# A change to a kernel

A Trainium2 kernel in raw Bass. Each change is traced through the code before it is run; then its result is given, and at the end why.

## The kernel

This version passes the check below. Parts that the changes do not touch are left out, as marked.

~~~python
from contextlib import ExitStack, contextmanager
import concourse.bass as bass
from concourse import mybir
F32 = mybir.dt.float32
I32 = mybir.dt.int32
BF16 = mybir.dt.bfloat16
ALU = mybir.AluOpType
ACT = mybir.ActivationFunctionType
AX_X = mybir.AxisListType.X
P = 128
CH = 7
GT = 14
OH = 8
WIN = 448
DG = 16
BG = 4
RW = 256
HALO = 48
MAXIN = 40
# ... lines 20 to 25 stand in the diff
SCALED = 4
HOTS = 3
LN_EPS = 1e-05
BN_EPS = 1e-05
class Chain:
    def __init__(self, eng, sem):
        self.eng, self.sem, self.n, self.steps = eng, sem, 0, 0
    def __call__(self, ins):
        ins.then_inc(self.sem, 1)
# ... lines 35 to 37 left out
    def loop(self, count, steps):
        base, before = self.n, self.steps
        with self.eng.Fori(0, count) as i:
            self.n = i * steps + base
            yield i
            assert self.steps - before == steps, (self.steps - before, steps)
        self.n = base + steps * count
def gnn_ffn(nc, x, src, dst, edge_weight, g_W1, g_b1, g_W2, g_b2, g_gamma, g_beta,
            gate_w, gate_b, e_W1, e_b1, e_W2, e_b2, out):
    N, D = x.shape
    E = src.shape[0]
    NX, _, H = e_W1.shape
    KC = D // P
    HC = H // P
    NT = -(-N // P)
    TAIL = N - (NT - 1) * P
    NP = NT * P
    NCH = NT // CH
    ET = -(-E // (P * 2 * GT)) * 2 * GT
    NG = ET // GT
# ... lines 58 to 63 left out
    FT = (2 * N + NX * (P - 1)) // P
    assert NT == NCH * CH and NP == NW * WIN and EFULL == RB - 1 and ET % (2 * OH) == 0 and KC == 2
    NB = DG // BG
    DT = DG * GT
    DR = DT * P // RW
    BW = BG * P
    CELLS = NB * NP * BW
    UNITS = NB * NT
    PACE = GT * P * N // E
    GG = NG - DG
    assert NG % (2 * DQ) == 0 and DQ * GT * P <= 2 * GT * D + 2 * GT * P + ASLOTS * BG * P
    RH = HALO + RW + HALO
    HW = RW // 2
    assert HW == P
    assert NB * BG == DG and DR * RW == DT * P and DR <= P and UNITS % ASLOTS == 0 and GG % 2 == 0
    assert CELLS + DT * P < 2 ** 24 and MAXIN % 8 == 0 and MAXIN < HALO
# ... lines 80 to 82 left out
    with ExitStack() as ctx:
        def sb(name, cols, dt=F32):
            return ctx.enter_context(nc.sbuf_tensor(name, [P, cols], dt))
        def sem(name):
            return ctx.enter_context(nc.semaphore(name))
        X = sb("X", NT * D)
        ACC = sb("ACC", KC * NP)
        arena = sb("arena", NX * (KC * H + HC * D))
        acc = ACC[:, :].rearrange("p (c n) -> p c n", c=KC)
        edge_row = [arena[:, n * EC:(n + 1) * EC] for n in range(8)]
# ... lines 93 to 96 left out
        G = arena[:, 0:at]
        S = arena[:, at:at + 2 * GT * P]
        eqw = arena[:, at:at + 8 * RW]
        wsum = arena[:, at + 8 * RW:at + 9 * RW]
        cell, hop = [arena[:, at + (9 + n) * RW:at + (9 + n) * RW + DT] for n in range(2)]
        assert 11 * RW <= 2 * GT * P
        at += 2 * GT * P
        A_in = arena[:, at:at + ASLOTS * BW]
# ... lines 105 to 110 stand in the diff
        cell_at, spare_at = [arena[:, rows_at + n * DT:rows_at + (n + 1) * DT] for n in range(2)]
        assert rows_at + 2 * DT <= NX * (KC * H + HC * D)
        LO = arena[:, at:at + 2 * OH * P]
        at += 2 * OH * P
        HI = arena[:, at:at + 2 * OH * NT]
        w1s = arena[:, 0:4 * KC * H]
        w2e = arena[:, NX * KC * H:NX * (KC * H + HC * D)]
        at = 0
# ... lines 119 to 123 left out
        lob = arena[:, 0:DQ * GT * P].bitcast(BF16)
# ... lines 125 to 139 left out
        assert at <= KC * NP
# ... lines 141 to 148 left out
        T8 = NT * NX
# ... lines 150 to 173 left out
        bad, bad2, flag_i = sb("bad", 4), sb("bad2", 4), sb("flag_i", 4, I32)
# ... lines 175 to 178 left out
        ident, before, ones, not_pad = [sb(n, P) for n in ("ident", "before", "ones", "not_pad")]
        zeros = sb("zeros", D)
        turns = sb("turns", 4)
        tmp = sb("tmp", 2 * D)
        rank8, place, spare = sb("rank8", NX), sb("place", 1), sb("spare", 1)
        iota7 = tmp[:, 0:CH * P // 2].bitcast(BF16)
        tile_at = sb("tile_at", FT)
        W1g, W2g = sb("W1g", KC * D), sb("W2g", KC * D)
        gw = sb("gw", KC * NX)
        b1g, b2g, gam, bet = [sb(n, D) for n in ("b1g", "b2g", "gam", "bet")]
        gb = sb("gb", NX)
        b2e = sb("b2e", NX * D)
        b1e = sb("b1e", NX * HC)
        deg, dinv, mask, rstd, nmr, sc, nb = [sb(n, NT) for n in ("deg", "dinv", "mask", "rstd", "nmr", "sc", "nb")]
        stats, mv = sb("stats", CH * 6), sb("mv", NT * 2)
        ln = sb("ln", 2 * D)
        mean_b, scale_b = sb("mean_b", D), sb("scale_b", D)
        b1rows, sd_b = ln, ln[:, 0:D]
        z_sum, sq_sum = tmp[:, 0:D], tmp[:, D:2 * D]
# ... lines 198 to 202 left out
        cap, capx, endx = sb("cap", NX), sb("capx", NX), sb("endx", NX)
        cap_i = sb("cap_i", NX, I32)
        wab, wcol = sb("wab", 4), sb("wcol", 4)
        dscr = sb("dscr", 1)
        psum = ctx.enter_context(nc.psum_tensor("psum", [P, 8, 512], F32))
        def bank(b, cols, n=1):
            return psum[:, b:b + n, :].rearrange("p b f -> p (b f)")[:, 0:cols]
        ld_edges, ld_const, ld_exp = sem("ld_edges"), sem("ld_const"), sem("ld_exp")
        ld_x = [sem(f"ld_x{n}") for n in range(NCH)]
# ... lines 212 to 216 left out
        dstT_set, base_bc, bad_set, bad_sum, flag_set = [sem(n) for n in ("dstT_set", "base_bc", "bad_set", "bad_sum", "flag_set")]
        b1_turned = sem("b1_turned")
        oh_free, hi_ready, deg_done = sem("oh_free"), sem("hi_ready"), sem("deg_done")
        var_set, sd_set, sc_set = sem("var_set"), sem("sd_set"), sem("sc_set")
        lob_ready, deg_summed, deg_spread, deg_turned = [sem(n) for n in ("lob_ready", "deg_summed", "deg_spread", "deg_turned")]
        moments_set, y_ready, y0_act, y0_dve = [sem(n) for n in ("moments_set", "y_ready", "y0_act", "y0_dve")]
        self_turned, self_added = sem("self_turned"), sem("self_added")
        ld_rows, cells_at = sem("ld_rows"), sem("cells_at")
# ... lines 225 to 231 stand in the diff
        gathered = [sem(f"gathered{n}") for n in range(GT)]
        s_ready, summed, added, agg_done = sem("s_ready"), sem("summed"), sem("added"), sem("agg_done")
        gen_staged, gen_turn, gen_gathered = sem("gen_staged"), sem("gen_turn"), sem("gen_gathered")
        sem_gen_chain, fast_chain = sem("gen_chain"), sem("fast_chain")
        gen_s, gen_summed, gen_added = sem("gen_s"), sem("gen_summed"), sem("gen_added")
        lin_done, lin_used = sem("lin_done"), sem("lin_used")
        src_ready = sem("src_ready")
        z_added = sem("z_added")
        sum_done, sq_ready, sq_used = sem("sum_done"), sem("sq_ready"), sem("sq_used")
        first_mean, shift_set, bn_set = sem("first_mean"), sem("shift_set"), sem("bn_set")
# ... lines 242 to 252 left out
            sem(n) for n in ("slots_set", "row_weights", "yb_ready")]
        may_add = sem("may_add")
        added_out = [sem(f"added_out{n}") for n in range(4)]
        xs_in = [sem(f"xs_in{n}") for n in range(XSLOTS // 2)]
        w1_in = [sem(f"w1_in{n}") for n in range(4)]
        f_turned, f_copied, h_done, h_act, o_done, ys_ready = [sem(n) for n in ("f_turned", "f_copied", "h_done", "h_act", "o_done", "ys_ready")]
        LOADS = 9
        ROW_LOADS = 8
# ... lines 261 to 275 stand in the diff
        def finished(g):
            return NT if g == NG else max(0, min(NT, (PACE * g - SLACK) // P))
        def blocks_under(t):
            g = next(g for g in range(NG + 1) if finished(g) > t)
            under = [d for d in range(min(g, DG)) if PACE * d + SLACK + P > P * t]
            return under[-1] // BG + 1 if under else 0
        def finish_of(layer):
            plan = units_of(layer)
            ends = [next((k for k, (n, m) in enumerate(plan) if n + m >= (b + 1) * NT), GG - 1) for b in range(NB)]
            ends = [-1 if (b + 1) * NT <= BEFORE[layer] else e for b, e in enumerate(ends)]
            free = []
            for t in range(NT):
                g = next(g for g in range(NG + 1) if finished(g) > t)
                blocks = NB if layer == 0 else blocks_under(t)
                free.append(max(g - DG + 1, ends[blocks - 1] + 1 if blocks else 0, 0))
# ... lines 291 to 297 stand in the diff
                while n < NT and len(mine) < most and free[order[n]] <= k:
                    mine.append(n)
                    n += 1
                groups.append(mine)
            return order, groups, list(range(n, NT))
        FINISH = [finish_of(layer) for layer in range(2)]
        SLOT_CH = [(NCH + 1) // 2, NCH // 2]
        FFN_TURNS = (FT - 2) // XSLOTS
        Y_DVE = 4
# ... lines 307 to 309 left out
        def by_eights(eng, step):
            for j in range(XSLOTS):
                step(j, j)
            with eng.Fori(1, FFN_TURNS) as i:
# ... lines 314 to 330 left out
        with nc.Block() as block:
            @block.sync
            def _(sp):
# ... lines 334 to 352 left out
                def load_x():
                    for c in range(NCH):
                        if c < NCH - 1:
                            sp.dma_start(tile3(X[:, c * CH * D:(c + 1) * CH * D]), rows_of(x, c)).then_inc(ld_x[c], 16)
                        else:
                            t0 = (NT - 1) * D
                            sp.dma_start(tile3(X[:, c * CH * D:t0], CH - 1), rows_of(x, c, CH - 1)).then_inc(ld_x[c], 16)
                            sp.dma_start(X[0:TAIL, t0:t0 + D], x[(NT - 1) * P:N, :]).then_inc(ld_x[c], 16)
                for b in range(NB):
                    if b == 1:
                        load_x()
                    sp.dma_start(pairs[b * NP * BW:(b + 1) * NP * BW, :].rearrange("(p r c) o -> p r (c o)", p=P, c=D),
                                 zeros[:, :].unsqueeze(1).broadcast_to([P, NP * BW // (P * D), D])).then_inc(filled[b], 16)
                sp.dma_start(rows_x[NP:NP + P, 0:D], zeros[:, :]).then_inc(spare_zeroed, 16)
                sp.dma_start(rows_x[NP:NP + P, D:DX], zeros[:, 0:DX - D]).then_inc(spare_zeroed, 16)
                sp.wait_ge(flag_set, 1)
                general = sp.value_load(flag_i[0:1, 0:1], min_val=0, max_val=1)
                def load_early():
                    for q in range(BEFORE[0] // ASLOTS):
                        n = q * ASLOTS
                        if n % NT == 0:
                            sp.wait_ge(paired[n // NT], 16 * BG * GT)
                        if q >= 3:
                            sp.wait_ge(dense_used, (q - 2) * ASLOTS)
                        sp.dma_start(early_at[region(q)].rearrange("p (u c) -> p u c", c=BW),
                                     pairs[n * P * BW:(n + ASLOTS) * P * BW, :].rearrange("(u p c) o -> p u (c o)", p=P, c=BW)
# ... lines 379 to 389 stand in the diff
                for c in range(NCH):
                    sp.wait_ge(y0_dve, Y_DVE * (c + 1))
                    sp.wait_ge(y0_act, (CH - Y_DVE) * (c + 1))
                    sp.dma_start(rows_of(y_tab[0], c), tile3(X[:, c * CH * D:(c + 1) * CH * D])).then_inc(y_stored[c % 2], 16)
                with sp.If(general == 0):
                    load_early()
                    load_pairs(0)
                for c in range(NCH):
                    sp.wait_ge(y_ready, CH * (c + 1))
                    sp.dma_start(rows_of(y_tab[1], c), tile3(X[:, c * CH * D:(c + 1) * CH * D])).then_inc(y_stored[c % 2], 16)
                with sp.If(general == 0):
                    load_pairs(1)
                    sp.wait_ge(dense_used, 2 * UNITS)
                sp.wait_ge(self_turned, 2 * NT)
                for n in range(2):
                    sp.wait_ge(y_stored[n], 32 * SLOT_CH[n])
                load_x()
                sp.dma_start(X[TAIL:P, (NT - 1) * D:NT * D], zeros[TAIL:P, :]).then_inc(ld_x[NCH - 1], 16)
                sp.wait_ge(agg_done, 2)
                for e in range(NX):
                    sp.dma_start(w2e[:, e * HC * D:(e + 1) * HC * D].rearrange("p (c d) -> p c d", c=HC),
                                 e_W2[e].rearrange("(c p) d -> p c d", p=P)).then_inc(ld_exp, 16)
                for c in range(NCH):
                    sp.wait_ge(lb_used, c + 1)
                    if c < NCH - 1:
                        sp.dma_start(rows_of(out, c), tile3(X[:, c * CH * D:(c + 1) * CH * D])).then_inc(total_set, 16)
                    else:
                        t0 = (NT - 1) * D
                        sp.dma_start(rows_of(out, c, CH - 1), tile3(X[:, c * CH * D:t0], CH - 1)).then_inc(total_set, 16)
                        sp.dma_start(out[(NT - 1) * P:N, :], X[0:TAIL, t0:t0 + D]).then_inc(total_set, 16)
                for c in range(NCH):
# ... lines 421 to 424 left out
                def first_weights(n):
                    e = sp.value_load(texp_i[0:1, n:n + 1], min_val=0, max_val=NX - 1)
                    if n >= 4:
                        sp.wait_ge(h_done, n - 3)
                    sp.dma_start(w1s[:, n % 4 * KC * H:(n % 4 + 1) * KC * H].rearrange("p (c h) -> p c h", c=KC),
# ... lines 430 to 438 left out
            def _(pool):
# ... lines 440 to 463 left out
                def take_turn(sem_turn, n, at=0):
                    pool.wait_ge(sem_turn, n)
                    g.tensor_tensor(turns[:, at:at + 1], zeros[:, 0:1], zeros[:, 1:2], ALU.add).then_inc(sem_turn, 1)
# ... lines 467 to 469 left out
                general = pool.value_load(flag_i[0:1, 0:1], min_val=0, max_val=1)
# ... lines 471 to 481 left out
                for layer in range(2):
                    for n in range(2):
                        pool.wait_ge(y_stored[n], 16 * SLOT_CH[n] * (layer + 1))
                    with pool.If(general == 0):
                        for k in range(GG):
                            if k >= 2:
                                pool.wait_ge(summed, GG * layer + k - 1)
                            elif layer == 0:
                                pool.wait_ge(dense_used, BEFORE[0] - (2 - k) * ASLOTS)
                            for j in range(GT):
                                n, t = k % 2 * GT + j, (DG + k) * GT + j
                                pool.indirect_dma_start(
                                    G[:, n * D:(n + 1) * D], None, y_tab[layer],
                                    bass.IndirectOffsetOnAxis(srcT[:, t:t + 1], 0)).then_inc(gathered[n // 2], 16)
# ... lines 496 to 537 left out
                for n in range(2):
                    pool.wait_ge(xn_stored[n], 16 * SLOT_CH[n])
                pool.wait_ge(spare_zeroed, 32)
                pool.wait_ge(total_set, 16 * (NCH + 1))
# ... lines 542 to 548 left out
                def scatter_add(n):
                    u = n % 4
                    pool.wait_ge(ys_ready, n + 1)
                    if n >= 4:
                        other = pool.value_load(gate_i[0:1, n:n + 1], min_val=0, max_val=16)
# ... lines 554 to 569 left out
            def _(act):
# ... lines 571 to 581 left out
                act.dma_start(b1rows[0:NX * HC, 0:P],
                              e_b1.rearrange("e (c p) -> (e c) p", p=P)).then_inc(ld_const, 16)
                for c in range(NCH):
                    act.wait_ge(ld_x[c], 32 if c == NCH - 1 else 16)
                    tiles = range(CH * c, CH * (c + 1))
                    for t in tiles:
                        chain(a.activation(tmp[:, 0:D], X[:, t * D:(t + 1) * D], ACT.Identity, scale=-1.0 / D,
                                           accum_out=nmean[:, t:t + 1]))
                    for t in tiles:
                        chain(a.activation(tmp[:, 0:D], X[:, t * D:(t + 1) * D], ACT.Square, bias=nmean[:, t:t + 1],
                                           accum_out=ssq[:, t:t + 1]))
                a.activation(tmp[:, D:D + 1], tmp[:, 0:1], ACT.Identity).then_inc(moments_set, 1)
                act.wait_ge(var_set, 1)
                a.activation(rstd[:, :], rstd[:, :], ACT.Sqrt).then_inc(sd_set, 1)
                act.wait_ge(var_set, 2)
                a.activation(deg[:, :], deg[:, :], ACT.Sqrt).then_inc(sd_set, 1)
                act.wait_ge(sc_set, 1)
                for c in range(NCH):
                    for j in range(Y_DVE, CH):
# ... lines 601 to 621 stand in the diff
                        act.wait_ge(lb_used, c - 1)
                    for j in range(CH):
                        q = c * CH + j
                        a.activation(slot(c % 2 * CH + j), X[:, q * D:(q + 1) * D], ACT.Identity,
                                     bias=nmr[:, q:q + 1], scale=rstd[:, q:q + 1]).then_inc(ln_ready, 1)
                def copy_turned(c):
                    for j in range(CH):
                        q = c * CH + j
                        act.wait_ge(n_turned, q + 1)
                        a.activation(acc[:, :, q * P:(q + 1) * P], turned(j).rearrange("p (c n) -> p c n", c=KC),
                                     ACT.Copy).then_inc(n_copied, 1)
# ... lines 633 to 637 left out
                for c in range(NCH):
# ... lines 639 to 644 left out
                    for q in range(c * CH, (c + 1) * CH):
                        a.activation(acc[:, :, q * P:(q + 1) * P],
                                     X[:, q * D:(q + 1) * D].rearrange("p (c n) -> p c n", c=KC), ACT.Identity,
                                     bias=nmr[:, q:q + 1], scale=rstd[:, q:q + 1]).then_inc(n_ready, 1)
                    if c + 2 < NCH:
# ... lines 650 to 652 left out
                def expert_rows(c):
                    if c >= 2:
                        act.wait_ge(xn_stored[c % 2], 16 * (c // 2))
                    for j in range(CH):
                        n, t = (c % 2) * CH + j, CH * c + j
                        a.activation(XN[:, n * DX:n * DX + D], X[:, t * D:(t + 1) * D], ACT.Identity,
                                     bias=nmr[:, t:t + 1], scale=rstd[:, t:t + 1]).then_inc(xn_ready, 1)
                def places(c):
                    _, at, node = hot_parts(c)
                    act.wait_ge(hot_at, c + 1)
                    a.activation(node[:, :, 0], at.rearrange("p n t -> p t n"), ACT.Copy,
                                 scale=place[:, 0:1]).then_inc(hot_place, 1)
                for c in range(NCH - 2):
                    expert_rows(c)
                for c in range(2 * NCH):
                    places(c)
                    if c in (2, 5):
                        expert_rows(NCH - 2 + c // 3)
                def gelu(j, slot):
                    e = act.value_load(texp_i[0:1, bass.ds(j, 1)], min_val=0, max_val=NX - 1)
# ... lines 673 to 680 left out
                def ffn_step(j, u):
# ... lines 682 to 689 left out
                    a.activation(ys[:, y * D:(y + 1) * D], yb[:, (u % 2) * D:(u % 2 + 1) * D], ACT.Copy,
                                 scale=wcol[:, y:y + 1]).then_inc(ys_ready, 1)
# ... lines 692 to 695 left out
            def _(dve):
# ... lines 697 to 702 left out
                v.memset(X[:, (NT - 1) * D:NT * D], 0.0).then_inc(pads_set, 1)
                v.memset(zeros[:, :], 0.0).then_inc(pads_set, 1)
# ... lines 705 to 727 left out
                seen, first = int_f[0:DR, 0:RH], int_f[0:DR, RH:2 * RH]
# ... lines 729 to 748 left out
                v.tensor_copy(flag_i[:, 0:1], bad[:, 0:1]).then_inc(flag_set, 1)
# ... lines 750 to 816 left out
                general = dve.value_load(flag_i[0:1, 0:1], min_val=0, max_val=1)
# ... lines 818 to 870 left out
                v.tensor_tensor(nb[:, :], nmr[:, :], dinv[:, :], ALU.mult).then_inc(sc_set, 1)
                dve.wait_ge(sc_set, 1)
                for c in range(NCH):
                    for j in range(Y_DVE):
                        t = CH * c + j
                        v.tensor_scalar(X[:, t * D:(t + 1) * D], X[:, t * D:(t + 1) * D], sc[:, t:t + 1],
                                        nb[:, t:t + 1], ALU.mult, ALU.add).then_inc(y0_dve, 1)
# ... lines 878 to 881 left out
                def finish(layer, i):
# ... lines 883 to 885 left out
                    if layer == 0:
                        if i >= 2:
                            dve.wait_ge(y_ready, i - 1)
                        v.scalar_tensor_tensor(out=tmp[:, (i % 2) * D:(i % 2 + 1) * D], in0=bank(4 + n % 2, D),
                                               scalar=dinv[:, t:t + 1], in1=b1g[:, :],
                                               op0=ALU.mult, op1=ALU.add).then_inc(lin_used, 1)
                        if i >= TURN_LAG:
                            take_self(1, i - TURN_LAG, FINISH[0][0][i - TURN_LAG], 6)
                    else:
                        shifted = b2g[:, :] if i == 0 else b2_shifted[:, :]
                        v.scalar_tensor_tensor(out=out_rows, in0=bank(4 + n % 2, D).rearrange("p (c n) -> p c n", c=KC),
                                               scalar=dinv[:, t:t + 1],
                                               in1=shifted.rearrange("p (c n) -> p c n", c=KC),
                                               op0=ALU.mult, op1=ALU.add).then_inc(lin_used, 1)
                        if i:
                            dve.wait_ge(lin_used, n + 1)
# ... lines 902 to 905 left out
                def add_square(i):
                    dve.wait_ge(sq_ready, i + 1)
                    sq = ln[:, (i % 2) * D:(i % 2 + 1) * D]
                    if i == 0:
                        v.tensor_copy(sq_sum, sq).then_inc(sq_used, 1)
                    else:
                        dve.wait_ge(sq_used, i)
                        v.tensor_tensor(sq_sum, sq_sum, sq, ALU.add).then_inc(sq_used, 1)
                def set_shift(chain):
                    t = FINISH[1][0][0]
                    rows = acc[:, :, t * P:(t + 1) * P]
# ... lines 917 to 921 left out
                    v.tensor_copy(dscr[:, :], zeros[:, 0:1]).then_inc(shift_set, 1)
                def finish_rest(layer, first, chain):
                    for i in range(first, NT):
# ... lines 925 to 927 left out
                    if layer == 0:
                        for i in range(NT - TURN_LAG, NT):
                            take_self(1, i, FINISH[0][0][i], 6)
                    else:
                        add_square(NT - 1)
                def aggregate(layer):
                    if layer == 0:
                        for n in range(SETS):
                            dve.wait_ge(self_turned, min(4 * n + 4, NT))
                            for t in range(4 * n, min(4 * n + 4, NT), 2):
                                m = min(2, NT - t)
                                v.tensor_copy(acc[:, :, t * P:(t + m) * P].rearrange("p c (t n) -> p c t n", n=P),
# ... lines 940 to 942 left out
                    with dve.If(general == 0):
                        def build(k):
                            for j in range(GT):
                                n, t = k % 2 * GT + j, (DG + k) * GT + j
                                v.tensor_scalar(S[:, n * P:(n + 1) * P], iota[:, 0:P], dst_rel[:, t:t + 1],
                                                wT[:, t:t + 1], ALU.is_equal, ALU.mult).then_inc(s_ready, 1)
                        def base_of(k):
                            return dve.value_load(base_i[0:1, k:k + 1], min_val=0, max_val=NP - P)
                        def add_block(b):
                            for k in range(BG):
                                n = DG * layer + b * BG + k
                                at = base_of(b * BG + k)
                                if k == 0:
                                    dve.wait_ge(dense_used, UNITS * layer + (b + 1) * NT)
                                dve.wait_ge(added, GG * layer + so_far[0])
# ... lines 958 to 963 stand in the diff
                            dve.wait_ge(summed, GG * layer + k + 1)
                            dve.wait_ge(added, GG * layer + k)
                            dve.wait_ge(dense_added, DG * layer + so_far[1])
                            a = acc[:, :, bass.ds(at, P)]
                            v.tensor_tensor(a, a, psum[:, 2 * (k % 2):2 * (k % 2) + 2, 0:P], ALU.add).then_inc(added, 1)
                            so_far[0] += 1
                        so_far = [0, 0]
                        blocks = 0
                        build(0)
                        for k, (first_unit, units) in enumerate(units_of(layer)):
                            while blocks < NB and (blocks + 1) * NT <= first_unit:
                                add_block(blocks)
                                blocks += 1
                            if k + 1 < GG:
                                build(k + 1)
                            while blocks < NB and (blocks + 1) * NT <= first_unit + units:
                                add_block(blocks)
                                blocks += 1
                            if layer == 1 and k and 0 in FINISH[1][1][k - 1]:
                                set_shift(chain_fast)
                            for i in FINISH[layer][1][k]:
                                finish(layer, i)
                            add_group(k)
                        dve.wait_ge(added, GG * (layer + 1))
                        v.memset(dscr[:, :], 0.0).then_inc(agg_done, 1)
                        finish_rest(layer, NT - len(FINISH[layer][2]), chain_fast)
                    with dve.Else():
                        with gen_chain.loop(ET, 1) as i:
                            v.tensor_copy(gstg[:, 0:1], srcT[:, bass.ds(i, 1)]).then_inc(gen_staged, 1)
                            gen_chain(v.tensor_scalar(dcol[:, :], offs[:, :], dstT[:, bass.ds(i, 1)], None, ALU.add))
                            for w in range(NW):
# ... lines 995 to 998 left out
                                a = acc[:, :, w * WIN:(w + 1) * WIN]
                                v.tensor_tensor(a, a, psum[:, 0:2, 0:WIN], ALU.add).then_inc(gen_added, 1)
# ... lines 1001 to 1011 left out
                v.tensor_copy(dscr[:, :], zeros[:, 0:1]).then_inc(var_set, 1)
# ... lines 1013 to 1081 left out
                v.tensor_copy(dscr[:, :], zeros[:, 0:1]).then_inc(choice_set, 1)
# ... lines 1083 to 1101 left out
                v.tensor_copy(dscr[:, :], zeros[:, 0:1]).then_inc(choice_set, 1)
# ... lines 1103 to 1146 left out
                def take_in(j, u):
                    static = isinstance(j, int)
# ... lines 1149 to 1161 left out
                def ffn_step(j, u):
                    static = isinstance(j, int)
# ... lines 1164 to 1175 left out
            def _(pe):
# ... lines 1177 to 1193 left out
                general = pe.value_load(flag_i[0:1, 0:1], min_val=0, max_val=1)
# ... lines 1195 to 1201 left out
                m.transpose(bank(6, NX * HC), b1rows[0:NX * HC, 0:P], ident[0:NX * HC, 0:NX * HC]).then_inc(b1_turned, 1)
                with pe.If(general == 0):
# ... lines 1204 to 1216 left out
                    m.transpose(bank(1, P)[0:2 * NG, :], tile_f[:, :], ident[:, :]).then_inc(deg_turned, 1)
# ... lines 1218 to 1220 left out
                with pe.Else():
                    m.matmul(bank(7, NT), ident[:, :], zeros[:, 0:NT], start=True, stop=False, skip_group_check=True)
                    with pe.Fori(0, ET // (2 * OH)) as i:
                        for h in range(2):
                            for j in range(OH):
                                n = h * OH + j
                                pe.wait_ge(hi_ready, i * (2 * OH) + (n + 1))
                                ins = m.matmul(bank(7, NT), LO[:, n * P:(n + 1) * P], HI[:, n * NT:(n + 1) * NT],
                                               start=False, stop=False, skip_group_check=True)
                            ins.then_inc(oh_free, 1)
                    m.matmul(bank(7, NT), ident[:, :], zeros[:, 0:NT], start=False, stop=True,
                             skip_group_check=True).then_inc(deg_done, 1)
                def turn_self(layer, n, t, b):
                    pe.wait_ge(y_ready, n + 1)
                    if n >= 2:
                        pe.wait_ge(self_added, NT * layer + n - 1)
                    for k in range(KC):
                        ins = m.transpose(bank(b + n % 2, D)[:, k * P:(k + 1) * P],
                                          X[:, t * D + k * P:t * D + (k + 1) * P], ident[:, :])
                    ins.then_inc(self_turned, 1)
                def linear(layer, i):
                    t, n, W = FINISH[layer][0][i], NT * layer + i, (W1g, W2g)[layer]
                    if n >= 2:
                        pe.wait_ge(lin_used, n - 1)
                    if layer == 1 and i == 1:
                        pe.wait_ge(shift_set, 1)
                    for k in range(KC):
                        ins = m.matmul(bank(4 + n % 2, D), acc[:, k, t * P:(t + 1) * P], W[:, k * D:(k + 1) * D],
                                       start=(k == 0), stop=(k == KC - 1))
                    ins.then_inc(lin_done, 1)
                    if layer == 0 and i >= TURN_LAG:
                        turn_self(1, i - TURN_LAG, FINISH[0][0][i - TURN_LAG], 6)
                def mean_of_first():
                    t = FINISH[1][0][0]
                    pe.wait_ge(lin_used, NT + 1)
                    m.matmul(bank(4 + (NT + 1) % 2, D).rearrange("p (c n) -> p c n", c=KC), ones[:, :],
                             acc[:, :, t * P:(t + 1) * P], start=True, stop=True).then_inc(first_mean, 1)
                def linear_rest(layer, first):
                    for i in range(first, NT):
                        if layer == 1 and i == 1:
                            mean_of_first()
                        linear(layer, i)
                    if layer == 0:
                        for i in range(NT - TURN_LAG, NT):
                            turn_self(1, i, FINISH[0][0][i], 6)
                def aggregate(layer):
                    pe.wait_ge(sc_set, 1)
                    def turn_set(n):
                        if n >= 3:
                            pe.wait_ge(self_added, 4 * (n - 2))
                        for t in range(4 * n, min(4 * n + 4, NT)):
                            c, j = divmod(t, CH)
                            pe.wait_ge(y0_dve, Y_DVE * c + min(j + 1, Y_DVE))
                            pe.wait_ge(y0_act, (CH - Y_DVE) * c + max(j + 1 - Y_DVE, 0))
                            for k in range(KC):
                                ins = m.transpose(bank(t // 2 % 6, 2 * D)[:, t % 2 * D + k * P:t % 2 * D + (k + 1) * P],
                                                  X[:, t * D + k * P:t * D + (k + 1) * P], ident[:, :])
                        ins.then_inc(self_turned, min(4, NT - 4 * n))
# ... lines 1279 to 1295 stand in the diff
                            sets, batches = 3, BEFORE[0] // ASLOTS
                            for q in range(batches):
                                pe.wait_ge(early_in[region(q)], q // 3 * 16 + 16)
                                for u in range(ASLOTS):
                                    ins = unit(q * ASLOTS + u, early_at[region(q)][:, u * BW:(u + 1) * BW])
                                    if q == batches - 1:
                                        ins.then_inc(dense_used, 1)
                                    elif u == ASLOTS - 1:
                                        ins.then_inc(dense_used, ASLOTS)
                                    if u % 3 == 2 and sets < SETS:
# ... lines 1306 to 1334 stand in the diff
                    with pe.Else():
                        if layer == 0:
                            for n in range(SETS):
                                turn_set(n)
                        pe.wait_ge(self_added, NT * (layer + 1))
                        with pe.Fori(0, ET) as i:
                            pe.wait_ge(gen_gathered, i * 16 + (16 * ET * layer + 16))
                            for w in range(NW):
                                pe.wait_ge(gen_s, i * NW + (ET * NW * layer + w + 1))
                                pe.wait_ge(gen_added, i * NW + (ET * NW * layer + w + 1))
                                for c in range(KC):
                                    ins = m.matmul(bank(c, WIN), G[:, c * P:(c + 1) * P], S[:, 0:WIN],
# ... lines 1347 to 1353 left out
                def add_up(total, lhs, rhs, first=False, last=False):
                    return m.matmul(total.rearrange("p (c n) -> p c n", c=KC), lhs[:, :], rhs,
                                    start=first, stop=last, skip_group_check=True)
# ... lines 1357 to 1359 left out
                add_up(acc_sum, ones, by_half(z_sum), first=True)
                add_up(acc_sum, not_pad, acc[:, :, (NT - 1) * P:NT * P], last=True).then_inc(sum_done, 1)
                pe.wait_ge(sq_used, NT)
                add_up(acc_sq, ones, by_half(sq_sum), first=True)
                add_up(acc_sq, not_pad, by_half(ln[:, ((NT - 1) % 2) * D:((NT - 1) % 2 + 1) * D]),
                       last=True).then_inc(sum_done, 1)
                def turn_normed(c, j):
# ... lines 1367 to 1370 left out
                    for k in range(KC):
                        ins = m.transpose(turned(j)[:, k * P:(k + 1) * P], acc[:, k, q * P:(q + 1) * P], ident[:, :])
                    ins.then_inc(n_turned, 1)
                def gate(q):
                    pe.wait_ge(n_copied, q + 1)
                    for k in range(KC):
                        m.matmul(bank(2, T8)[:, q * NX:(q + 1) * NX], acc[:, k, q * P:(q + 1) * P],
                                 gw[:, k * NX:(k + 1) * NX], start=(k == 0), stop=(k == KC - 1))
                for c in range(NCH):
                    lag = 2 if c == NCH - 1 else CH
# ... lines 1381 to 1385 left out
                m.matmul(bank(3, 8), ident[:, :], zeros[:, 0:8], start=True, stop=True).then_inc(logit_done, 1)
# ... lines 1387 to 1399 left out
                m.matmul(bank(3, 8), ident[:, :], zeros[:, 0:8], start=True, stop=True).then_inc(slots_done, 1)
                pe.wait_ge(b1_turned, 2)
                pe.wait_ge(ld_exp, 16 * NX)
# ... lines 1403 to 1411 left out
                def hidden(j, s, s4):
                    pe.wait_ge(w1_in[s4], j // 4 * 16 + 16 if isinstance(j, int) else (j - s4) * 4 + 16)
# ... lines 1414 to 1429 left out
                def ffn_step(j, u):
                    static = isinstance(j, int)
# ... lines 1432 to 1462 left out
~~~

## The check

Each version is built for the chip and then run in the instruction-level simulator with its race detector on. The run must end, and the outputs must be finite and agree with the reference within bounds. A version can fail by a data race, a semaphore race, a deadlock, NaN or inf, wrong values, a read of memory that it has not written, or a refusal by the build. The simulator fills memory that was never written with NaN and refuses most reads of bytes that still belong to an earlier tile.

## Change 1, to the kernel above

~~~diff
--- before.py
+++ after.py
@@ -20,6 +20,8 @@
 DQ = 7
 KEY = 8192
 ASLOTS = 7
+SLOTS = (5, 6)
+LOOPED = 26
 XSLOTS = 8
 XLEAD = 6
 SLACK = 80
@@ -105,6 +107,8 @@
         early_at = [A_in] + [G[:, h * GT * D:(h + 1) * GT * D] for h in range(2)]
         assert GT * D == ASLOTS * BW
         rows_at = at + ASLOTS * BW
+        XS = arena[:, rows_at:rows_at + max(SLOTS) * D]
+        assert rows_at + max(SLOTS) * D <= NX * (KC * H + HC * D)
         src_h, dst_h, w_h, key_h = [arena[:, rows_at + n * RH:rows_at + (n + 1) * RH] for n in range(4)]
         src_h, dst_h = src_h.bitcast(I32), dst_h.bitcast(I32)
         rows_at += 4 * RH
@@ -225,7 +229,8 @@
         pairs_summed, pairs_turned, cells_set = sem("pairs_summed"), sem("pairs_turned"), sem("cells_set")
         filled = [sem(f"filled{n}") for n in range(NB)]
         paired = [sem(f"paired{n}") for n in range(NB)]
-        a_in = [sem(f"a_in{n}") for n in range(ASLOTS)]
+        a_in = [sem(f"a_in{n}") for n in range(max(SLOTS))]
+        unit_ready, blank = sem("unit_ready"), sem("blank")
         early_in = [sem(f"early_in{n}") for n in range(3)]
         dense_used, dense_added = sem("dense_used"), sem("dense_added")
         y_stored = [sem(f"y_stored{n}") for n in range(2)]
@@ -261,15 +266,15 @@
         BEFORE = (63, 0)
         assert BEFORE[0] % ASLOTS == 0 and NT % ASLOTS == 0 and (UNITS - BEFORE[0]) % ASLOTS == 0
         SETS = -(-NT // 4)
-        PER_GROUP = ((5, 1), (16, 3))
+        MORE = (3, 4)
+        assert all(2 * m % SLOTS[n] == 0 for n, m in enumerate(SLOTS)) and LOOPED % 2 == 0
         TURN_LAG = 3
         def region(q):
             return (q - BEFORE[0] // ASLOTS + 1) % 3
         def units_of(layer):
             n, plan = BEFORE[layer], []
             for g in range(GG):
-                up, per = PER_GROUP[layer]
-                m = min(BEFORE[layer] + (g + 1) * up // per, UNITS) - n if g < GG - 1 else UNITS - n
+                m = min(SLOTS[layer] if g < LOOPED else MORE[layer], UNITS - n) if g < GG - 1 else UNITS - n
                 plan.append((n, m))
                 n += m
             return plan
@@ -291,7 +296,7 @@
             order = sorted(range(NT), key=lambda t: (0 if layer == 0 else min(free[t], GG), t))
             groups, n = [], 0
             for k in range(GG):
-                most = 1 if layer == 1 and n == 0 else 2 if k in ends else 4 - layer
+                most = 0 if k < LOOPED else 1 if layer == 1 and n == 0 else 4
                 if layer == 1 and n == 1 and groups[-1]:
                     most = 0
                 mine = []
@@ -379,11 +384,14 @@
                                      ).then_inc(early_in[region(q)], 16)
                 def load_pairs(layer):
                     for n in range(BEFORE[layer], UNITS):
-                        m = layer * UNITS + n
-                        u = m % ASLOTS
+                        m, q = layer * UNITS + n, n - BEFORE[layer]
+                        u = q % SLOTS[layer]
                         if layer == 0 and n % NT == 0:
                             sp.wait_ge(paired[n // NT], 16 * BG * GT)
-                        sp.wait_ge(dense_used, m - ASLOTS + 1)
+                        if q >= SLOTS[layer]:
+                            sp.wait_ge(dense_used, m - SLOTS[layer] + 1)
+                        else:
+                            sp.wait_ge(dense_used, UNITS if layer else n - ASLOTS + 1)
                         sp.dma_start(A_in[:, u * BW:(u + 1) * BW],
                                      pairs[n * P * BW:(n + 1) * P * BW, :].rearrange("(p c) o -> p (c o)", c=BW)
                                      ).then_inc(a_in[u], 16)
@@ -601,21 +609,49 @@
                         t = CH * c + j
                         a.activation(X[:, t * D:(t + 1) * D], X[:, t * D:(t + 1) * D], ACT.Identity,
                                      bias=nb[:, t:t + 1], scale=sc[:, t:t + 1]).then_inc(y0_act, 1)
-                for i, t in enumerate(FINISH[0][0]):
-                    if i == 0:
-                        for n in range(2):
-                            act.wait_ge(y_stored[n], 16 * SLOT_CH[n])
-                    act.wait_ge(lin_used, i + 1)
-                    a.activation(X[:, t * D:(t + 1) * D], tmp[:, (i % 2) * D:(i % 2 + 1) * D], ACT.Relu,
-                                 scale=dinv[:, t:t + 1]).then_inc(y_ready, 1)
-                for i, t in enumerate(FINISH[1][0]):
-                    if i == 0:
-                        act.wait_ge(shift_set, 1)
-                    act.wait_ge(lin_used, NT + i + 1)
-                    if i >= 2:
-                        act.wait_ge(sq_used, i - 1)
-                    a.activation(ln[:, (i % 2) * D:(i % 2 + 1) * D].rearrange("p (c n) -> p c n", c=KC),
-                                 acc[:, :, t * P:(t + 1) * P], ACT.Square).then_inc(sq_ready, 1)
+                def rows_ready(layer, i):
+                    t = FINISH[layer][0][i]
+                    act.wait_ge(lin_used, NT * layer + i + 1)
+                    if layer == 0:
+                        if i == 0:
+                            for n in range(2):
+                                act.wait_ge(y_stored[n], 16 * SLOT_CH[n])
+                        a.activation(X[:, t * D:(t + 1) * D], tmp[:, (i % 2) * D:(i % 2 + 1) * D], ACT.Relu,
+                                     scale=dinv[:, t:t + 1]).then_inc(y_ready, 1)
+                    else:
+                        if i == 0:
+                            act.wait_ge(shift_set, 1)
+                        if i >= 2:
+                            act.wait_ge(sq_used, i - 1)
+                        a.activation(ln[:, (i % 2) * D:(i % 2 + 1) * D].rearrange("p (c n) -> p c n", c=KC),
+                                     acc[:, :, t * P:(t + 1) * P], ACT.Square).then_inc(sq_ready, 1)
+                def stage_rows(layer, n):
+                    b, t = divmod(n, NT)
+                    q = n - BEFORE[layer]
+                    u = q % SLOTS[layer]
+                    uses = len(range(u, UNITS - BEFORE[0], SLOTS[0])) if layer else 0
+                    act.wait_ge(a_in[u], 16 * (uses + q // SLOTS[layer] + 1))
+                    if t == 0:
+                        act.wait_ge(blank, NB * layer + b)
+                    a.activation(XS[:, u * D:(u + 1) * D], X[:, t * D:(t + 1) * D], ACT.Copy).then_inc(unit_ready, 1)
+                act.wait_ge(y0_dve, Y_DVE * NCH)
+                general = act.value_load(flag_i[0:1, 0:1], min_val=0, max_val=1)
+                for layer in range(2):
+                    with act.If(general == 0):
+                        for n in range(units_of(layer)[0][1]):
+                            stage_rows(layer, BEFORE[layer] + n)
+                        for k in range(GG):
+                            for i in FINISH[layer][1][k]:
+                                rows_ready(layer, i)
+                            if k + 1 < GG:
+                                first_unit, units = units_of(layer)[k + 1]
+                                for n in range(first_unit, first_unit + units):
+                                    stage_rows(layer, n)
+                        for i in range(NT - len(FINISH[layer][2]), NT):
+                            rows_ready(layer, i)
+                    with act.Else():
+                        for i in range(NT):
+                            rows_ready(layer, i)
                 def norm_x(c):
                     act.wait_ge(ld_x[c], 80 if c == NCH - 1 else 32)
                     if c >= 2:
@@ -958,6 +994,8 @@
                                 dve.wait_ge(dense_added, n)
                                 a = acc[:, :, bass.ds(at, P)]
                                 v.tensor_tensor(a, a, psum[:, 6:8, k * P:(k + 1) * P], ALU.add).then_inc(dense_added, 1)
+                            dve.wait_ge(dense_added, DG * layer + (b + 1) * BG)
+                            v.memset(psum[:, 6:8, :], 0.0).then_inc(blank, 1)
                             so_far[1] += BG
                         def add_group(k):
                             at = base_of(DG + k)
@@ -1279,17 +1317,18 @@
                     with pe.If(general == 0):
                         def unit(n, table):
                             b, t = divmod(n, NT)
-                            if t == 0 and b + NB * layer:
-                                pe.wait_ge(dense_added, BG * (NB * layer + b))
+                            if t == 0 and b:
+                                pe.wait_ge(blank, b)
                             for c in range(KC):
                                 ins = m.matmul(bank(6 + c, BW), X[:, t * D + c * P:t * D + (c + 1) * P], table,
-                                               start=(t == 0), stop=(t == NT - 1))
+                                               start=(t == 0), stop=(t == NT - 1), skip_group_check=True)
                             return ins
-                        def dense(n):
-                            mm = layer * UNITS + n - BEFORE[0]
-                            u = mm % ASLOTS
-                            pe.wait_ge(a_in[u], mm // ASLOTS * 16 + 16)
-                            unit(n, A_in[:, u * BW:(u + 1) * BW]).then_inc(dense_used, 1)
+                        def dense(u, ready):
+                            pe.wait_ge(unit_ready, ready)
+                            for c in range(KC):
+                                ins = m.matmul(bank(6 + c, BW), XS[:, u * D + c * P:u * D + (c + 1) * P],
+                                               A_in[:, u * BW:(u + 1) * BW], start=False, stop=True, skip_group_check=True)
+                            ins.then_inc(dense_used, 1)
                         if layer == 0:
                             for n in range(3):
                                 turn_set(n)
@@ -1306,29 +1345,45 @@
                                         turn_set(sets)
                                         sets += 1
                         pe.wait_ge(self_added, NT * (layer + 1))
-                        for k, (first_unit, units) in enumerate(units_of(layer)):
-                            if GG * layer + k >= 2:
-                                pe.wait_ge(added, GG * layer + k - 1)
+                        staged = UNITS - BEFORE[0] if layer else 0
+                        def group(turn, h, units, first, mine):
+                            static = isinstance(turn, int)
+                            if not static or layer or turn:
+                                pe.wait_ge(added, turn * 2 + (GG * layer + h - 1))
                             for j in range(GT):
-                                n = k % 2 * GT + j
-                                pe.wait_ge(s_ready, GG * GT * layer + k * GT + j + 1)
+                                n = h * GT + j
+                                if j % (GT // 2) == 0:
+                                    pe.wait_ge(s_ready, turn * (2 * GT) + (GG * GT * layer + n + GT // 2))
                                 if j % 2 == 0:
-                                    pe.wait_ge(gathered[n // 2], 32 * (GG // 2 * layer + k // 2 + 1))
+                                    pe.wait_ge(gathered[n // 2], turn * 32 + 32 * (GG // 2 * layer + 1))
                                 for c in range(KC):
-                                    ins = m.matmul(bank(2 * (k % 2) + c, P), G[:, n * D + c * P:n * D + (c + 1) * P],
+                                    ins = m.matmul(bank(2 * h + c, P), G[:, n * D + c * P:n * D + (c + 1) * P],
                                                    S[:, n * P:(n + 1) * P], start=(j == 0), stop=(j == GT - 1))
                                 if j == GT - 1:
                                     ins.then_inc(summed, 1)
                                 for d in range(units * j // GT, units * (j + 1) // GT):
-                                    dense(first_unit + d)
-                                if layer == 1 and k and j == 2 and 0 in FINISH[1][1][k - 1]:
-                                    mean_of_first()
-                                if j % 3 == 2 and j // 3 < len(FINISH[layer][1][k]):
-                                    i = FINISH[layer][1][k][j // 3]
-                                    blocks = NB if layer == 0 else blocks_under(FINISH[1][0][i])
-                                    if DG * layer + blocks:
-                                        pe.wait_ge(dense_added, DG * layer + BG * blocks)
-                                    linear(layer, i)
+                                    q = first + d if static else h * units + d
+                                    dense(q % SLOTS[layer], staged + q + 1 if static else turn * (2 * units) + (staged + q + 1))
+                                if static:
+                                    mine(2 * turn + h, j)
+                        def linears(k, j):
+                            if layer == 1 and k and j == 2 and 0 in FINISH[1][1][k - 1]:
+                                mean_of_first()
+                            if j % 3 == 2 and j // 3 < len(FINISH[layer][1][k]):
+                                i = FINISH[layer][1][k][j // 3]
+                                blocks = NB if layer == 0 else blocks_under(FINISH[1][0][i])
+                                if DG * layer + blocks:
+                                    pe.wait_ge(dense_added, DG * layer + BG * blocks)
+                                linear(layer, i)
+                        if layer == 0:
+                            for h in range(2):
+                                group(0, h, SLOTS[0], h * SLOTS[0], linears)
+                        with pe.Fori(1 - layer, LOOPED // 2) as i:
+                            for h in range(2):
+                                group(i, h, SLOTS[layer], 0, None)
+                        for k in range(LOOPED, GG):
+                            first_unit, units = units_of(layer)[k]
+                            group(k // 2, k % 2, units, first_unit - BEFORE[layer], linears)
                         pe.wait_ge(added, GG * (layer + 1))
                         pe.wait_ge(dense_added, DG * (layer + 1))
                         linear_rest(layer, NT - len(FINISH[layer][2]))
~~~

### Trace

1. Hunks in order.
- Constants: `SLOTS = (5, 6)`, `LOOPED = 26`.
- Arena: new `XS` at `rows_at`, six slots of D columns, over the `src_h` to `key_h` bytes.
- Semaphores: `a_in` goes from 7 to 6; `unit_ready` and `blank` are new.
- Plan: `units_of` gives 5 or 6 units per group up to group 25, then 3 or 4.
- `finish_of`: no finishes before group 26, then up to 4 (1 for the first of layer 1).
- SP `load_pairs`: slot `q % SLOTS[layer]`, new `dense_used` thresholds.
- ACT: `rows_ready` and the new `stage_rows`, which copies an X tile to XS, under a branch on `general`.
- DVE `add_block`: a memset of banks 6 and 7, counted by `blank`.
- PE `unit` and `dense`: `blank` waits, `start=False` on XS.
- PE groups: layer 0 turn 0 static, then a `Fori`, then static groups from 26.

2. Sizes. N and E are not printed. NT is a multiple of 7, and `NP = NW * WIN` fits NT = 49 (6272 = 14 * 448). That gives UNITS = 196 and 133 staged units in layer 0. GG = 40 is consistent with the old rates of 5 and 16/3 per group. These are working numbers; each finding is tested for dependence on them.

3. Do the XS bytes clash with live rows? G is 7168 columns if it starts at 0 with 28 slots, S 3584, A_in 3584, so `rows_at` is 14336. The four RH rows (352 each) reach 15744. Layer 0 uses slots 0 to 4, up to 15616, which is only the `src_h`..`key_h` area. `cell_at` starts at 15744 and is touched only by slot 5, in layer 1. The first layer 0 write waits on `a_in[0]`, which follows `dense_used` 57 and therefore `paired[0]` and `paired[1]`. The lines that read `src_h` are left out, but the scatter follows the cells computed from them. The later `w2e` load waits `dense_used` 2 * UNITS and `agg_done` 2, so XS reads are over by then.

4. Layer 0 A_in reuse. `region(8)` is 0, so the last early batch, units 56..62, sits in A_in. For n=63, q=0 the wait is `n - ASLOTS + 1` = 57, and unit 56 has left slot 0. For n=67 it is 61, unit 60 in slot 4. At q=5, n=68 the wait is `m - SLOTS[layer] + 1` = 64, and unit 63 has left slot 0. The last, n=195, waits for 191, unit 190. The same completion also frees the XS slot, since `stage_rows` waits on `a_in[u]` after that DMA.

5. PE loop counts in layer 0. Turn 1, h=0: `added` ≥ 2+(0-1) = 1, as group 2 needs. `s_ready` at j=0: 28+7 = 35; at j=7: 28+14 = 42, covering its half. `gathered`: 32+32 = 64 for the second use. `dense`, d=0: slot 0, ready 10+1 = 11, the 11th staged unit, and 10 % 5 = 0. Turn 12, h=1, d=4: q=9, ready 120+10 = 130, slot 4. Static group 26 has first = 193-63 = 130, slot 0, ready 131. The counts match.

6. The block boundary at unit 98, the first of group 7. ACT waits `blank` ≥ 2. DVE runs `add_block(1)` in group 6, after `build(7)`, waiting `dense_used` ≥ 98, which needs only staged units. At unit 147, inside group 16, `dense_used` 147 comes before ACT's block and `blank` 3 follows. The memset is held behind `dense_added` of its own block. No cycle. The `start=False` matmuls then add onto zero, which is the one seed that is safe whichever way the written bits stand, as the Trainium skill says on PSUM.

7. Does that zero survive until layer 1? Layer 0's fourth `blank` follows `dense_added` 16. Then `linear(0, i)` runs, and `turn_self(1, ..., 6)` transposes into `bank(6 + n % 2, D)`, columns 0..255 of banks 6 and 7. The old code opened each block with `start=(t == 0)`. The new `dense` has `start=False`, and `stage_rows(1, 0)` waits only `blank` ≥ 4, already met before those transposes. No printed line clears the banks again, so layer 1's first block would add onto transposed rows. `take_self` is left out and could only change this by clearing. As printed, this is a wrong value, if execution gets that far.

8. Layer 1 `a_in` counts. SP uses `u = q % SLOTS[layer]`, so in layer 0 only slots 0..4 are incremented, and `a_in[5]` ends layer 0 at 0. ACT computes `uses = len(range(u, UNITS - BEFORE[0], SLOTS[0])) if layer else 0`.
- u=0: range(0,133,5) has 27 members, and slot 0 did get 27 loads (q=0..130). First layer 1 wait is 16*28 = 448, met by the first new load.
- u=4: range(4,133,5) has 26 members, 4..129; real loads 26. Right.
- u=5: range(5,133,5) has 26 members, 5..130, yet layer 0 made no load to slot 5. The first wait is 16*(26+0+1) = 432.

9. Can slot 5 ever reach 432 for that wait? In layer 1, SP loads q=5 after `dense_used` ≥ 196, so `a_in[5]` = 16. The next load of slot 5 is q=11, m=207, which waits `dense_used` ≥ 207-6+1 = 202, the completion of unit 5. PE reaches unit 5 in `group(0, 0, 6, 0, None)` at d=5 with `pe.wait_ge(unit_ready, ready)` at 133+6 = 139. ACT has given 133+5 = 138, since it is stopped in `stage_rows(1, 5)` on 432. SP also stops earlier, at q=6..10, once its threshold passes unit 4. Nothing else printed increments `a_in`. The cycle is ACT on `a_in[5]`, SP on `dense_used`, PE on `unit_ready`.

10. Does this depend on the guessed sizes? The range from 5 is nonempty whenever layer 0 has more than 5 staged units; 26 looped groups of 5 guarantee that. It needs `general == 0`, the path the kernel's early loads and staging exist for.

11. Is anything in layer 0 met before? ACT: `rows_ready` for group k comes before staging k+1, while PE's `linear` in group k needs only `lin_used` and `dense_added`, whose units are already staged. `y_stored` waits are kept at i=0. The relu outputs in X reach layer 1 staging through SP's `y_ready` wait, the store and `a_in`, so that read is ordered. `act.wait_ge(y0_dve, ...)` covers DVE's X tiles, and `y0_act` is ordered through PE's early work and SP's `dense_used`. The DVE memset and the later transposes are linked by `lin_used` and `y_ready`, coming after the memset on DVE's FIFO. No earlier failure is printed.

12. Ranking. The stale banks 6 and 7 would corrupt layer 1, but units 0..4 only put finite sums there and no output is compared before the stop. The `a_in[5]` count is certain on every schedule: ACT, SP and PE should stop at unit 5 of layer 1, with DVE behind them. The forecast is a hang.

Verdict before the run: it deadlocks (chance of passing: 3 in 100).

### Result

The version deadlocked.

~~~text
DeadlockException: Deadlock detected!
simulate(): machine quiescent with 25 timeline(s) still parked — deadlock:
  core 0 I-10128: parked on SemWait { wait: SyncWait { sync_type: semaphore, id: 158, ant_name: Some("a_in5"), wait_mode: sem_ge_imm, wait_value: Some(432), wait_reg: None }, receive_overhead_ns: 8 }
  core 0 I-15392: parked on SemWait { wait: SyncWait { sync_type: semaphore, id: 183, ant_name: Some("summed"), wait_mode: sem_ge_imm, wait_value: Some(42), wait_reg: None }, receive_overhead_ns: 11 }
[cut]
~~~

## Trying a fix

Steps 8 and 9 found it: ACT is parked on `a_in5` at 432 = 16 * (26 + 0 + 1), with 26 loads never made. Slots from `SLOTS[0]` need zero earlier uses. Step 7's stale banks and the dropped `2 if k in ends` are mended too; the printed message is cut.

~~~diff
--- before.py
+++ after.py
@@ -297,5 +297,5 @@
             groups, n = [], 0
             for k in range(GG):
-                most = 0 if k < LOOPED else 1 if layer == 1 and n == 0 else 4
+                most = 0 if k < LOOPED else 1 if layer == 1 and n == 0 else 2 if k in ends else 4
                 if layer == 1 and n == 1 and groups[-1]:
                     most = 0
@@ -630,8 +630,8 @@
                     q = n - BEFORE[layer]
                     u = q % SLOTS[layer]
-                    uses = len(range(u, UNITS - BEFORE[0], SLOTS[0])) if layer else 0
+                    uses = len(range(u, UNITS - BEFORE[0], SLOTS[0])) if layer and u < SLOTS[0] else 0
                     act.wait_ge(a_in[u], 16 * (uses + q // SLOTS[layer] + 1))
                     if t == 0:
-                        act.wait_ge(blank, NB * layer + b)
+                        act.wait_ge(blank, (NB + 1) * layer + b)
                     a.activation(XS[:, u * D:(u + 1) * D], X[:, t * D:(t + 1) * D], ACT.Copy).then_inc(unit_ready, 1)
                 act.wait_ge(y0_dve, Y_DVE * NCH)
@@ -1006,4 +1006,7 @@
                             v.tensor_tensor(a, a, psum[:, 2 * (k % 2):2 * (k % 2) + 2, 0:P], ALU.add).then_inc(added, 1)
                             so_far[0] += 1
+                        if layer == 1:
+                            dve.wait_ge(self_added, 2 * NT)
+                            v.memset(psum[:, 6:8, :], 0.0).then_inc(blank, 1)
                         so_far = [0, 0]
                         blocks = 0
~~~

Slot 5 now waits for 16. A fifth `blank` clears banks 6 and 7 after `self_added` reaches 2 * NT, before staging releases layer 1. Group 35 would otherwise put a third `linear` on `lin_used` while DVE awaits `dense_used` in `add_block(3)`; two finishes avoid that. The risks are the left-out `take_self`, assumed to count `self_added` once per tile, and layer 1 code that no run has reached. Chance of passing: 77 in 100.

The patched version passed the check.

The pass confirms the slot 5 count. No run tested alone the fifth clearing of banks 6 and 7 or the limit of two finishes, and the patched version was not run on a chip. The deadlock forecast for group 35 rests on working sizes, and counting `self_added` once per tile is inferred from PE's printed waits, since `take_self` is left out. The patch cures the fault. It limits block-end groups to two finishes.

## Why change 1 failed

A threshold must count increments actually made on that semaphore. The rule comes from the code: `load_pairs` is the producer, and its slot modulus differs between the layers. Before the change both layers used seven slots, and `dense` took its threshold from one running number, `mm // ASLOTS`. A chip would hang too when `general == 0`, since the same waits stand in its program (not run).

The trace in hindsight. Steps 8 and 9 decided it. One detail in step 9 is false: "SP also stops earlier, at q=6..10". Those loads wait for `dense_used` 197 to 201, and units 0 to 4 of layer 1 bring it to 201, so SP goes on to q=11, which waits for 202. Step 11 is also wrong that `linear` needs only `lin_used` and `dense_added`: in layer 0, from `i >= TURN_LAG`, it calls `turn_self`, which waits on `y_ready` and `self_added`. The forecast did not rest on that. The message's 432 confirms the 26 earlier uses that the guessed sizes gave, since 432 = 16*27; `summed` 42 agrees with GG = 40. Step 7's second fault did not show in the failing run: by the printed code PE ran units 0 to 4 of layer 1 into banks 6 and 7 before it stopped, but no output was compared. The patched version lacks it: DVE clears both banks once more, and ACT's first staging in layer 1 waits for that `blank`. `take_self` remained unseen. Step 3's claim about the last `src_h` reads rested on left-out lines. The trace passed over the dropped `2 if k in ends`. The patch restores it, and no run shows whether it was needed.

To carry over. When two phases share slot semaphores but use different numbers of slots, recount each slot's earlier increments from the producer's own modulus, starting with any slot that the earlier phase did not use. When `start=True` is dropped, check that, at every block's first matmul, each element it writes is still zero or has its written-bit clear.
